# A change to a kernel

A Trainium2 kernel in raw Bass. Each change is traced through the code before it is run; then its result is given, and at the end why.

## The inputs

The reference program's inputs, by name, type and shape:

~~~text
x: float32 [12500, 32]
src: int32 [200000]
dst: int32 [200000]
edge_attr_3: float32 [200000, 3]
edge_attr_5: float32 [200000, 5]
edge_type_86: int32 [200000]
edge_weight1: float32 [200000, 1]
L0_gnn_W: float32 [6, 8, 8]
L1_gnn_weight: float32 [16, 32, 32]
L1_gnn_w_comp: float32 [86, 16]
L1_gnn_self_loop_weight: float32 [32, 32]
L1_gnn_A1_w: float32 [32, 32]
L1_gnn_A1_b: float32 [32]
L1_gnn_A2_w: float32 [32, 32]
L1_gnn_A2_b: float32 [32]
L1_gnn_rel_emb: float32 [86, 32]
~~~

## The kernel

This version passes the check below. Parts that the changes do not touch are left out, as marked.

~~~python
import concourse.bass as bass
from concourse import mybir
from contextlib import ExitStack
import numpy as np
F32 = mybir.dt.float32
I32 = mybir.dt.int32
I16 = mybir.dt.int16
U8 = mybir.dt.uint8
BF16 = mybir.dt.bfloat16
ALU = mybir.AluOpType
ACT = mybir.ActivationFunctionType
AX_X = mybir.AxisListType.X
N, F = 12500, 32
E = 200000
NREL, NBASE = 86, 16
P = 128
M = -(-N // P)
NPAD = M * P
NWIN = NPAD + P
J = 12
GE = P * J
FULL = E // GE
JT = -(-(E - FULL * GE) // P)
NG = FULL + 1
T = FULL * J + JT
EPAD = T * P
WN = 16
JH = J // 2
HW = JH * WN
NCH = 7
MC = M // NCH
MQ = P // F
MU = 3 * MQ
NU = -(-M // MU)
KA = F + 1
KT = KA + NBASE
C0, C1 = 9, 17
PASSES = -(-N // WN)
QS = [[0, 3, 5, 7, 9], [0, 5, 9, 13, 17]]
CQ = [3, 5]
NOWHERE = NWIN + 1
EPS = 1e-5
SUMS0, CENTRED0, SUMS1 = (slice(a * F, (a + 1) * F) for a in range(3))
OUT = [slice(0, 2 * F), SUMS1]
assert NOWHERE < 1 << 15 and NREL <= 1 << 8
assert NCH * MC == M and FULL % 2 == 0 and JT <= JH
def gathers_of_pass(q):
    return len(range(q, NG, 4)) * J - (J - JT if q == FULL % 4 else 0)
class Group:
    def __init__(self, i, r, k):
        self.i, self.r, self.k = i, r, k
        self.b = r % 2
        self.q = r % 4
        self.s = i * 4 + r
        self.tail = isinstance(self.s, int) and self.s == FULL
        self.nj = JT if self.tail else J
    def order(self):
        return self.k * NG + self.s + 1
    def order2(self):
        return self.k * len(range(self.b, NG, 2)) + self.i * 2 + self.r // 2 + 1
    def order4(self):
        return self.k * len(range(self.q, NG, 4)) + self.i + self.r // 4 + 1
    def halves(self):
        return -(-self.nj // JH), min(self.nj, JH) * WN
    def gathers(self):
        if self.tail:
            return gathers_of_pass(self.q)
        return self.i * J + (self.r // 4 + 1) * J
def unit(u):
    return slice(u * MU, min((u + 1) * MU, M))
def wait(eng, sem, n):
    if not isinstance(n, int) or n > 0:
        eng.wait_ge(sem, n)
def over_steps(eng, k, body, lag):
    def step(i, r):
        body([Group(i, r - d, k) if not isinstance(i, int) or 0 <= i * 4 + r - d < NG else None for d in range(lag + 1)])
    for t in range(4):
        step(0, t)
    with eng.Fori(0, FULL // 4 - 1) as i:
        for u in range(4):
            step(i, 4 + u)
    for t in range(FULL // 4 * 4, NG + lag):
        step(0, t)
def all_steps(body, lag):
    for s in range(NG + lag):
        body([Group(0, s - d, 0) if 0 <= s - d < NG else None for d in range(lag + 1)])
def build(nc, x, src_t, dst_t, dnext_t, dst, etype, edge, tile_first, tile_last, group_first, group_last, group_of_tile,
          place_first, ramp, cg, w0, w1, a1b, a2, a2b, relT, wcomp, out):
    h_table = [nc.dram_tensor(f"h_table{n}", (NPAD, F), F32).ap() for n in range(2)]
    dst_short = nc.dram_tensor("dst_short", (EPAD,), I16).ap()
    typ_short = nc.dram_tensor("typ_short", (EPAD,), U8).ap()
    p_table = nc.dram_tensor("p_table", (NWIN, 3 * KA), BF16).ap()
    with ExitStack() as ctx:
        def sb(name, shape, dt=F32):
            return ctx.enter_context(nc.sbuf_tensor(name, shape, dt))
        def sem(name):
            return ctx.enter_context(nc.semaphore(name))
        ps = ctx.enter_context(nc.psum_tensor("ps", [P, 8, 512], F32))
        G_ps = ps[:, 0:2, :]
        ex_ps = ps[:, 2:4, :]
        oT_ps = ps[0:2 * F, 4, :]
        o_ps = ps[0:HW, 5, 0:4 * F].rearrange("p (h o) -> p h o", h=2)
        win_ps = ps[0:3 * F, 6, 0:P]
        agg_ps = [ps[:, b, 0:MC * F].rearrange("p (m f) -> p m f", f=F) for b in range(2)]
        hT_ps = [ps[:, 2 + b, 0:MU // MQ * P] for b in range(2)]
        p_ps = [ps[:, 4 + b, 0:MU * KA] for b in range(2)]
        ramp_sb = sb("ramp_sb", [P, P + 2])
        iota_row, iota_col, node_in_tile = ramp_sb[:, 0:P], ramp_sb[:, P:P + 1], ramp_sb[0:HW, P + 1:P + 2]
        ident = sb("ident", [P, P])
        zero = sb("zero", [P, 3 * KA], BF16)
        eps = sb("eps", [P, 1])
        cg_sb = sb("cg_sb", [P, CQ[0], F])
        w0_sb = sb("w0_sb", [P, CQ[0], F])
        w0c = sb("w0c", [P, CQ[0], 2 * F])
        w0_sum = sb("w0_sum", [P, CQ[0]])
        w1_sb = sb("w1_sb", [P, CQ[1], F])
        a1b_sb = sb("a1b_sb", [F, KA])
        a2_sb = sb("a2_sb", [F, F])
        a2b_sb = sb("a2b_sb", [F, 1])
        relT_sb = sb("relT_sb", [F, NREL])
        relb_sb = sb("relb_sb", [F, NREL])
        p_w4 = sb("p_w4", [P, MQ * KA])
        rel_tab = sb("rel_tab", [NREL, KT])
        rel_left = sb("rel_left", [NREL, KT])
        rel_3 = sb("rel_3", [NREL, 3, KT], BF16)
        X = sb("X", [P, M, F])
        H = sb("H", [P, M, F])
        squares = sb("squares", [P, 2, MC, F])
        row_sum = sb("row_sum", [P, M])
        row_var = sb("row_var", [P, M])
        row_std = sb("row_std", [P, M])
        row_rstd = sb("row_rstd", [P, M])
        hT = sb("hT", [P, 2, MU // MQ * P])
        p_left = sb("p_left", [P, M, KA])
        h0 = p_left[:].rearrange("p m k -> p (m k)")[:, 0:M * F].rearrange("p (m f) -> p m f", f=F)
        h_rows = [h0, H[:]]
        aggT = sb("aggT", [3 * F, NWIN])
        bases = sb("bases", [1, 2, NG], I32)
        node_all = sb("node_all", [P, 2, NG])
        rel_all = sb("rel_all", [P, T])
        rel_group = sb("rel_group", [P, T])
        last_all = sb("last_all", [P, T])
        place = sb("place", [HW, NG, 2])
        span_max = sb("span_max", [1, 2])
        too_wide = sb("too_wide", [1, 2])
        beyond = sb("beyond", [1, 1], I32)
        idx = sb("idx", [P, T], I32)
        coef0 = sb("coef0", [P, 2, J, C0])
        dst_b = sb("dst_b", [P, 2, GE], I16)
        typ_b = sb("typ_b", [NREL, 2, GE], U8)
        p_win = sb("p_win", [P, 2, 3, KA], BF16)
        xg = sb("xg", [P, 4, J, F])
        S = sb("S", [P, 2, J, WN])
        dstT = sb("dstT", [P, J, P], BF16)
        typT = sb("typT", [NREL, J, P], BF16)
        prod = sb("prod", [P, J, F])
        dots = sb("dots", [P, J])
        score = sb("score", [P, J])
        score_r = sb("score_r", [P, J])
        att = sb("att", [P, J])
        coef1 = sb("coef1", [P, 2, J, C1])
        Z = sb("Z", [P, 2, J, C1 * WN])
        R = sb("R", [HW, 2, 2, P])
        G_sb = sb("G_sb", [P, CQ[1], 2, HW])
        oT_sb = sb("oT_sb", [2 * F, 2, HW])
        o_sb = sb("o_sb", [HW, 2, 2 * F])
        room = Z[:].rearrange("p b j z -> p (b j z)").bitcast(I32)
        dst_all, dnext_all, first_all, group_all = (room[:, i * T:(i + 1) * T] for i in range(4))
        scratch = sb("scratch", [P, 5 * NG + 2 * T], I32)
        base_all, place_all = scratch[:, 0:NG], scratch[0:HW, NG:3 * NG].rearrange("p (g h) -> p g h", h=2)
        group_row = [scratch[0:1, (3 + i) * NG:(4 + i) * NG] for i in range(2)]
        tile_row = [scratch[0:1, 5 * NG + i * T:5 * NG + (i + 1) * T] for i in range(2)]
# ... lines 173 to 185 left out
        span_set, span_max_set, wide_set, beyond_set = sem("span_set"), sem("span_max_set"), sem("wide_set"), sem("beyond_set")
        windows_set, place_set = sem("windows_set"), sem("place_set")
        pw_ps_ready, pw_set = sem("pw_ps_ready"), sem("pw_set")
        sum_set, centred_set, squares_set, var_set = sem("sum_set"), sem("centred_set"), sem("squares_set"), sem("var_set")
# ... lines 190 to 199 left out
        class Edge:
            def __init__(self, n):
                self.coef_in = [sem(f"coef_in{n}_{b}") for b in range(2)]
                self.rows_in = [sem(f"rows_in{n}_{b}") for b in range(2)]
                self.pwin_in = [sem(f"pwin_in{n}_{b}") for b in range(2)]
                self.gathered = [sem(f"gathered{n}_{q}") for q in range(4)]
# ... lines 206 to 233 left out
        block = ctx.enter_context(nc.Block())
        def all_passes(eng, passes, restart=None, finish=None):
            passes(0)
            eng.wait_ge(beyond_set, 1)
            too_far = eng.value_load(beyond[0:1, 0:1], min_val=0, max_val=1)
            with eng.If(too_far):
                if restart:
                    restart()
                with eng.Fori(1, PASSES + 1) as k:
                    passes(k)
                if finish:
                    finish()
        @block.sync
        def _(sp):
# ... lines 248 to 266 left out
            def store_h(n, c):
                table = h_table[n].rearrange("(p m) f -> p m f", m=M)
                sp.wait_ge(h_set, n * NCH + c + 1)
                sp.dma_start(table[:, c * MC:(c + 1) * MC, :], h_rows[n][:, c * MC:(c + 1) * MC, :])\
                  .then_inc(h_stored[n], 16)
            def store_p(u):
                table = p_table[0:NPAD, :].rearrange("(p m) k -> p m k", m=M)
                sp.wait_ge(p_set, u + 1)
                sp.dma_start(table[:, unit(u), :], p_rows[:, unit(u)].rearrange("p m a k -> p m (a k)")).then_inc(p_stored, 16)
            def edge_loads(n):
                L = layers[n]
                def tiles(g):
                    return slice(FULL * J, T) if g.tail else bass.ds(g.s * J, J)
                def pass_started(g):
                    if isinstance(g.s, int) and g.s < 2 and not isinstance(g.k, int):
                        sp.wait_ge(L.added, g.k * NG)
                        sp.nop().then_inc(L.load_go, 1)
                        sp.wait_ge(L.moved_on, g.k * 3)
                        sp.nop().then_inc(L.load_go, 1)
                def load_coefs(g):
                    wait(sp, L.Z_set, g.order() * 2 - 4)
                    sp.nop().then_inc(L.load_go, 1)
                    sp.dma_start(coef0[:, g.b, 0:g.nj, :], edge[:, tiles(g), :]).then_inc(L.coef_in[g.b], 16)
                def load_rows(g):
                    b, ne = g.b, g.nj * P
                    edges = slice(FULL * GE, EPAD) if g.tail else bass.ds(g.s * GE, GE)
                    wait(sp, L.typT_set, g.order() - 2)
                    sp.nop().then_inc(L.load_go, 1)
                    sp.dma_start(dst_b[:, b, 0:ne], dst_short[edges].partition_broadcast(P)).then_inc(L.rows_in[b], 16)
                    sp.dma_start(typ_b[:, b, 0:ne], typ_short[edges].partition_broadcast(NREL)).then_inc(L.rows_in[b], 16)
                def load_pwin(g):
                    base = sp.value_load(bases[0:1, n, bass.ds(g.s, 1)], min_val=0, max_val=NPAD)
                    wait(sp, L.ex_done, g.order() - 2)
                    sp.nop().then_inc(L.load_go, 1)
                    sp.dma_start(p_win[:, g.b].rearrange("p a k -> p (a k)"), p_table[bass.ds(base, P), :])\
                      .then_inc(L.pwin_in[g.b], 16)
                def early(g, groups):
                    return isinstance(g.s, int) and isinstance(g.k, int) and g.s < groups
                def loads(g):
                    pass_started(g)
                    if n == 0:
                        load_coefs(g)
                    else:
                        if not early(g, 2):
                            load_rows(g)
                        load_pwin(g)
# ... lines 313 to 342 left out
        def _(pool):
            def edge_gathers(n):
                L = layers[n]
                def gather(g):
                    wait(pool, L.summed, g.order() - 4)
                    pool.nop().then_inc(L.gather_go, 1)
                    for t in range(g.s * J, g.s * J + g.nj):
                        pool.indirect_dma_start(
                            xg[:, g.q, t - g.s * J, :], None, h_table[n],
                            bass.IndirectOffsetOnAxis(ap=idx[:, t:t + 1], axis=0)).then_inc(L.gathered[g.q], 16)
                def one_pass(k):
                    if not isinstance(k, int):
                        pool.wait_ge(L.added, k * NG)
                        pool.nop().then_inc(L.gather_go, 1)
                        pool.inc_swdge_sem(L.gathered, [16 * gathers_of_pass(q) for q in range(4)], mode="sub")
                        pool.nop().then_inc(L.recounted, 1)
                    for s in range(NG):
                        gather(Group(0, s, k))
# ... lines 361 to 367 left out
        def _(pe):
            def turn_agg(rows, c, used, count, done):
                wait(pe, used, count)
                for m in range(MC):
                    at = c * MC + m
                    last = pe.transpose(agg_ps[c % 2][:, m, :], aggT[rows, at:at + M * (P - 1) + 1:M], ident[rows, rows])
                last.then_inc(done, 1)
            def node_tables(u):
                if u < NU:
                    pe.wait_ge(h_set, NCH + -(-unit(u).stop // MC))
                    wait(pe, hT_set, u - 1)
                    for m in range(0, unit(u).stop - u * MU, MQ):
                        four = H[:, u * MU + m:min(u * MU + m + MQ, M), :].rearrange("p m f -> p (m f)")
                        last = pe.transpose(hT_ps[u % 2][0:four.shape[1], m * F:m * F + P], four, ident[:])
                    last.then_inc(h_turned, 1)
                if u >= 1:
                    v = u - 1
                    pe.wait_ge(hT_set, v + 1)
                    wait(pe, p_high_set, v - 1)
                    for m in range(0, unit(v).stop - v * MU, MQ):
                        k = min(MQ, M - v * MU - m)
                        last = pe.matmul(p_ps[v % 2][:, m * KA:(m + k) * KA], hT[0:k * F, v % 2, m * F:m * F + P],
                                         p_w4[0:k * F, 0:k * KA], start=True, stop=True)
                    last.then_inc(p_mm, 1)
            def edge_sums(n):
                L = layers[n]
                qs, cq = QS[n], CQ[n]
                no = OUT[n].stop - OUT[n].start
                weights = w0c if n == 0 else w1_sb
                def attention_rows(g):
                    pe.wait_ge(L.typT_set, g.order())
                    pe.wait_ge(L.pwin_in[g.b], g.order2() * 16)
                    wait(pe, L.coef_set, g.order() - 1)
                    for j in range(g.nj):
                        to = ex_ps[:, j // JH, j % JH * KT:j % JH * KT + KT]
                        for a in range(3):
                            pe.matmul(to, typT[:, j, :], rel_3[:, a, :], start=(a == 0), stop=False)
                        for a in range(3):
                            last = pe.matmul(to[:, 0:KA], dstT[:, j, :], p_win[:, g.b, a, :], start=False, stop=(a == 2))
                    last.then_inc(L.ex_done, 1)
                def project(g):
                    hh, w = g.halves()
                    pe.wait_ge(L.G_set, g.order())
                    wait(pe, L.oT_set, g.order() - 1)
                    for c in range(cq):
                        rows = P if c < cq - 1 else F
                        last = pe.matmul(oT_ps[0:no, 0:hh * w], weights[0:rows, c, :], G_sb[0:rows, c, 0:hh, 0:w],
                                         start=(c == 0), stop=(c == cq - 1))
                    last.then_inc(L.projected, 1)
                def turn(g):
                    hh, w = g.halves()
                    pe.wait_ge(L.oT_set, g.order())
                    wait(pe, L.o_set, g.order() - 1)
                    pe.nop().then_inc(L.turn_go, 1)
                    for h in range(hh):
                        last = pe.transpose(o_ps[0:w, h, 0:no], oT_sb[0:no, h, 0:w], ident[0:no, 0:no])
                    last.then_inc(L.turned, 1)
                def place_rows(g):
                    hh, w = g.halves()
                    pe.wait_ge(L.o_set, g.order())
                    pe.wait_ge(L.R_set, g.order())
                    wait(pe, L.added, g.order() - 1)
                    pe.nop().then_inc(L.turn_go, 1)
                    for h in range(hh):
                        last = pe.matmul(win_ps[OUT[n]], o_sb[0:w, h, 0:no], R[0:w, g.b, h, :], start=(h == 0),
                                         stop=(h == hh - 1), tile_position=(0, OUT[n].start))
                    last.then_inc(L.placed, 1)
                def sum_edges(g, back):
                    wait(pe, L.G_set, g.order() - 1)
                    pe.wait_ge(L.gathered[g.q], g.gathers() * 16)
                    pe.wait_ge(L.Z_set, g.order() * 2 - 1)
                    for j in range(g.nj):
                        if j == JH:
                            pe.wait_ge(L.Z_set, g.order() * 2)
                        bank = G_ps[:, j // JH, 0:cq * HW].rearrange("p (c j n) -> p c j n", c=cq, j=JH)
                        for q in range(4):
                            last = pe.matmul(bank[q * F:(q + 1) * F, 0:qs[q + 1] - qs[q], j % JH, :], xg[:, g.q, j, :],
                                             Z[:, g.b, j, qs[q] * WN:qs[q + 1] * WN], start=True, stop=True,
                                             tile_position=(0, q * F))
                        if j == g.nj - 1:
                            last.then_inc(L.summed, 1)
                        if back and j == min(g.nj, J // 3) - 1:
                            turn(back)
                        if back and j == min(g.nj, 2 * J // 3) - 1:
                            place_rows(back)
                def step(gs):
                    if n == 1 and gs[0]:
                        attention_rows(gs[0])
                    if gs[2]:
                        project(gs[2])
                    if gs[1]:
                        sum_edges(gs[1], gs[2])
                    elif gs[2]:
                        turn(gs[2])
                        place_rows(gs[2])
                def one_pass(k):
                    if not isinstance(k, int):
                        pe.wait_ge(L.recounted, k)
                        over_steps(pe, k, step, 2)
                    else:
                        all_steps(step, 2)
# ... lines 469 to 471 left out
            for q in range(MQ):
                pe.matmul(ps[q * F:(q + 1) * F, 6, 0:KA], a2_sb[:], a1b_sb[:], start=True, stop=True, tile_position=(0, q * F))
            pe.matmul(ps[0:NREL, 7, 0:KA], relb_sb[:], a1b_sb[:], start=True, stop=True).then_inc(pw_ps_ready, 1)
            pe.wait_ge(ident_set, 1)
            pe.wait_ge(w0_set, 3)
# ... lines 477 to 494 left out
        def _(act):
            def node_rows(n, c):
                if c < NCH:
                    act.wait_ge(agg_used if n else centred_set, c + 1)
                    if c >= 2:
                        act.wait_ge(var_set, n * NCH + c - 1)
                    act.activation(squares[:, c % 2], H[:, c * MC:(c + 1) * MC, :], ACT.Square).then_inc(squares_set, 1)
                if c >= 1:
                    act.wait_ge(var_set, n * NCH + c)
                    act.activation(row_std[:, (c - 1) * MC:c * MC], row_var[:, (c - 1) * MC:c * MC], ACT.Sqrt,
                                   bias=eps[:, 0:1], scale=1.0 / F).then_inc(std_set, 1)
            def node_tables(u):
                if u < NU:
                    act.wait_ge(h_turned, u + 1)
                    wait(act, p_mm, u - 1)
                    k, n = min(MQ, M - u * MU) * F, -(-(unit(u).stop - u * MU) // MQ) * P
                    act.activation(hT[0:k, u % 2, 0:n], hT_ps[u % 2][0:k, 0:n], ACT.Copy).then_inc(hT_set, 1)
                if u >= 1:
                    v = u - 1
                    act.wait_ge(p_mm, v + 1)
                    rows = p_ps[v % 2][:, 0:(unit(v).stop - v * MU) * KA].rearrange("p (m k) -> p m k", k=KA)
                    act.activation(p_left[:, unit(v), :], rows, ACT.Copy).then_inc(p_full_set, 1)
                    act.activation(p_rows[:, unit(v), 0, :], rows, ACT.Copy).then_inc(p_high_set, 1)
            def edge_copies(n):
                L = layers[n]
                cq = CQ[n]
                no = OUT[n].stop - OUT[n].start
                def attention(g):
                    act.wait_ge(L.score_set, g.order())
                    act.activation(score_r[:, 0:g.nj], score[:, 0:g.nj], ACT.Relu).then_inc(L.score_r_set, 1)
                    act.wait_ge(L.score_r_set, g.order())
                    act.activation(att[:, 0:g.nj], score_r[:, 0:g.nj], ACT.Tanh, scale=float(F) ** -0.5)\
                       .then_inc(L.att_set, 1)
                def copy_G(g):
                    hh, w = g.halves()
                    act.wait_ge(L.summed, g.order())
                    wait(act, L.projected, g.order() - 1)
                    bank = G_ps[:, 0:hh, 0:cq * HW].rearrange("p h (c w) -> p h c w", c=cq)
                    to = G_sb[:, 0:cq, 0:hh, 0:w].rearrange("p c h w -> p h c w")
                    act.activation(to[0:F, :, cq - 1, :], bank[0:F, :, cq - 1, 0:w], ACT.Copy)
                    act.activation(to[:, :, 0:cq - 1, :], bank[:, :, 0:cq - 1, 0:w], ACT.Copy).then_inc(L.G_set, 1)
                def copy_oT(g):
                    hh, w = g.halves()
                    act.wait_ge(L.projected, g.order())
                    wait(act, L.turned, g.order() - 1)
                    act.activation(oT_sb[0:no, 0:hh, 0:w], oT_ps[0:no, 0:hh * w].rearrange("p (h w) -> p h w", h=hh),
                                   ACT.Copy).then_inc(L.oT_set, 1)
                def copy_o(g):
                    hh, w = g.halves()
                    act.wait_ge(L.turned, g.order())
                    wait(act, L.placed, g.order() - 1)
                    act.activation(o_sb[0:w, 0:hh, 0:no], o_ps[0:w, 0:hh, 0:no], ACT.Copy).then_inc(L.o_set, 1)
                def step(gs):
                    if n == 1 and gs[1]:
                        attention(gs[1])
                    if gs[2]:
                        copy_G(gs[2])
                        copy_oT(gs[2])
                        copy_o(gs[2])
# ... lines 554 to 563 left out
            for q in range(MQ):
                at = slice(q * F, (q + 1) * F)
                act.activation(p_w4[at, q * KA:(q + 1) * KA], ps[at, 6, 0:KA], ACT.Copy).then_inc(pw_set, 1)
            act.activation(rel_tab[:, 0:KA], ps[0:NREL, 7, 0:KA], ACT.Copy).then_inc(pw_set, 1)
            act.wait_ge(short_set, 2)
            act.dma_start(dst_short.rearrange("(p t) -> p t", t=T), dst_16).then_inc(short_stored, 16)
# ... lines 570 to 577 left out
        def _(dve):
            def node_rows(n):
                for c in range(NCH + 2):
                    new, mid, old = (slice(a * MC, (a + 1) * MC) for a in (c, c - 1, c - 2))
                    o = n * NCH + c + 1
                    if n == 1 and c < NCH:
                        dve.wait_ge(centred_turned, c + 1)
                        dve.tensor_tensor(H[:, new, :], H[:, new, :], agg_ps[c % 2], ALU.add).then_inc(agg_used, 1)
                    if 1 <= c <= NCH:
                        dve.wait_ge(squares_set, o - 1)
                        dve.tensor_reduce(row_var[:, mid], squares[:, (c - 1) % 2], AX_X, ALU.add).then_inc(var_set, 1)
                    if n == 0 and c < NCH:
                        dve.wait_ge(x_in[c], 16)
                        dve.tensor_reduce(row_sum[:, new], X[:, new, :], AX_X, ALU.add).then_inc(sum_set, 1)
                    if c >= 2:
                        dve.wait_ge(std_set, o - 2)
                        dve.reciprocal(row_rstd[:, old], row_std[:, old]).then_inc(rstd_set, 1)
                    if n == 0 and c < NCH:
                        dve.wait_ge(sum_set, o)
                        dve.scalar_tensor_tensor(out=H[:, new, :], in0=row_sum[:, new].unsqueeze(2).broadcast_to([P, MC, F]),
                                                 scalar=-1.0 / F, in1=X[:, new, :], op0=ALU.mult, op1=ALU.add)\
                           .then_inc(centred_set, 1)
                    if c >= 2:
                        dve.wait_ge(rstd_set, o - 2)
                        dve.wait_ge(squares_set, o - 2)
                        dve.scalar_tensor_tensor(out=h_rows[n][:, old, :], in0=H[:, old, :], scalar=0.0,
                                                 in1=row_rstd[:, old].unsqueeze(2).broadcast_to([P, MC, F]),
                                                 op0=ALU.max, op1=ALU.mult).then_inc(h_set, 1)
            def split_p(c):
                at = unit(c)
                dve.wait_ge(p_high_set, c + 1)
                dve.tensor_tensor(p_left[:, at, :], p_left[:, at, :], p_rows[:, at, 0, :], ALU.subtract).then_inc(p_left_set, 1)
                dve.wait_ge(p_left_set, c + 1)
                dve.tensor_copy(p_rows[:, at, 1, :], p_left[:, at, :]).then_inc(p_mid_set, 1)
                dve.wait_ge(p_mid_set, c + 1)
                dve.tensor_tensor(p_rows[:, at, 2, :], p_left[:, at, :], p_rows[:, at, 1, :], ALU.subtract).then_inc(p_set, 1)
            def edge_work(n):
                L = layers[n]
                C = C0 if n == 0 else C1
                def tiles(v, g):
                    return v[:, FULL * J:T] if g.tail else v[:, bass.ds(g.s * J, J)]
                def one_hots(g):
                    b, nj, o = g.b, g.nj, g.order()
                    wait(dve, L.Z_set, o * 2 - 4)
                    dve.tensor_tensor(S[:, b, 0:nj, :], tiles(rel_all, g).unsqueeze(2).broadcast_to([P, nj, WN]),
                                      iota_row[:, 0:WN].unsqueeze(1).broadcast_to([P, nj, WN]), ALU.is_equal)\
                       .then_inc(L.S_set, 1)
                    if n == 1:
                        dve.tensor_copy(coef1[:, b, 0:nj, NBASE], tiles(last_all, g)).then_inc(L.last_set, 1)
                        dve.wait_ge(L.rows_in[b], g.order2() * 32)
                        wait(dve, L.ex_done, o - 1)
                        node = node_all[:, n, FULL:NG] if g.tail else node_all[:, n, bass.ds(g.s, 1)]
                        dve.tensor_scalar(dstT[:, 0:nj, :].rearrange("p j e -> p (j e)"), dst_b[:, b, 0:nj * P], node, None,
                                          ALU.is_equal).then_inc(L.dstT_set, 1)
                        dve.wait_ge(L.dstT_set, o)
                        dve.tensor_scalar(typT[:, 0:nj, :].rearrange("p j e -> p (j e)"), typ_b[:, b, 0:nj * P],
                                          iota_col[0:NREL], None, ALU.is_equal).then_inc(L.typT_set, 1)
                def banks(v, nj):
                    return v.rearrange("p (h j) f -> p h j f", j=min(nj, JH))
                def ex_rows(nj):
                    return ex_ps[:, 0:-(-nj // JH), 0:min(nj, JH) * KT].rearrange("p h (j k) -> p h j k", k=KT)
                def scores(g):
                    nj, o = g.nj, g.order()
                    rows = ex_rows(nj)
                    dve.wait_ge(L.gathered[g.q], g.gathers() * 16)
                    dve.wait_ge(L.ex_done, o)
                    dve.tensor_tensor(banks(prod[:, 0:nj, :], nj), banks(xg[:, g.q, 0:nj, :], nj), rows[:, :, :, 0:F],
                                      ALU.mult).then_inc(L.prod_set, 1)
                    dve.wait_ge(L.prod_set, o)
                    dve.tensor_reduce(dots[:, 0:nj], prod[:, 0:nj, :], AX_X, ALU.add).then_inc(L.dots_set, 1)
                    dve.wait_ge(L.dots_set, o)
                    two, jj = "p (h j) -> p h j", min(nj, JH)
                    dve.tensor_tensor(score[:, 0:nj].rearrange(two, j=jj), dots[:, 0:nj].rearrange(two, j=jj),
                                      rows[:, :, :, F], ALU.add).then_inc(L.score_set, 1)
                def coefficients(g):
                    nj = g.nj
                    dve.wait_ge(L.att_set, g.order())
                    dve.tensor_tensor(banks(coef1[:, g.b, 0:nj, 0:NBASE], nj), ex_rows(nj)[:, :, :, KA:KT],
                                      banks(att[:, 0:nj].unsqueeze(2).broadcast_to([P, nj, NBASE]), nj),
                                      ALU.mult).then_inc(L.coef_set, 1)
                def spread(g):
                    b, nj, o = g.b, g.nj, g.order()
                    if n == 0:
                        dve.wait_ge(L.coef_in[b], g.order2() * 16)
                        coef = coef0[:, b, 0:nj, :]
                    else:
                        dve.wait_ge(L.coef_set, o)
                        dve.wait_ge(L.last_set, o)
                        coef = coef1[:, b, 0:nj, :]
                    dve.wait_ge(L.S_set, o)
                    wait(dve, L.summed, o - 2)
                    for lo in range(0, nj, JH):
                        js, k = slice(lo, min(lo + JH, nj)), min(JH, nj - lo)
                        dve.tensor_tensor(Z[:, b, js, 0:C * WN].rearrange("p j (c n) -> p j c n", n=WN),
                                          coef[:, js, :].unsqueeze(3).broadcast_to([P, k, C, WN]),
                                          S[:, b, js, :].unsqueeze(2).broadcast_to([P, k, C, WN]),
                                          ALU.mult).then_inc(L.Z_set, 2 if g.tail else 1)
                    hh, w = g.halves()
                    wait(dve, L.placed, o - 2)
                    at = place[0:w, FULL, 0:hh] if g.tail else place[0:w, bass.ds(g.s, 1), :].rearrange("p a h -> p (a h)")
                    dve.tensor_tensor(R[0:w, b, 0:hh, :], at.unsqueeze(2).broadcast_to([w, hh, P]),
                                      iota_row[0:w].unsqueeze(1).broadcast_to([w, hh, P]), ALU.is_equal)\
                       .then_inc(L.R_set, 1)
                def add(g):
                    base = dve.value_load(bases[0:1, n, bass.ds(g.s, 1)], min_val=0, max_val=NPAD)
                    dve.wait_ge(L.placed, g.order())
                    wait(dve, L.added, g.order() - 1)
                    window = aggT[OUT[n], bass.ds(base, P)]
                    dve.tensor_tensor(window, window, win_ps[OUT[n]], ALU.add).then_inc(L.added, 1)
                def step(gs):
                    if n == 1 and gs[1]:
                        scores(gs[1])
                    if gs[0]:
                        one_hots(gs[0])
                    if n == 1 and gs[1]:
                        coefficients(gs[1])
                    if gs[3]:
                        add(gs[3])
                    if gs[1]:
                        spread(gs[1])
                def restart():
                    dve.wait_ge(L.added, NG)
                    dve.memset(aggT[OUT[n], :], 0.0).then_inc(L.restarted, 1)
                    dve.tensor_scalar(rel_all[:], rel_group[:], float(WN), None, ALU.add).then_inc(L.restarted, 1)
                    dve.tensor_scalar(node_all[:, n, :], node_all[:, n, :], float(-WN), None, ALU.add).then_inc(L.restarted, 1)
                    dve.tensor_scalar(bases[:, n, :], bases[:, n, :], float(-WN), None, ALU.add).then_inc(L.restarted, 1)
                    dve.tensor_copy(place[:].rearrange("p g h -> p (g h)"), node_in_tile.broadcast_to([HW, NG * 2]))\
                       .then_inc(L.restarted, 1)
                    dve.wait_ge(L.restarted, 5)
                def one_pass(k):
                    if not isinstance(k, int):
                        dve.wait_ge(L.added, k * NG)
                        dve.tensor_scalar(rel_all[:], rel_all[:], float(-WN), None, ALU.add).then_inc(L.moved_on, 1)
                        dve.tensor_scalar(node_all[:, n, :], node_all[:, n, :], float(WN), None, ALU.add).then_inc(L.moved_on, 1)
                        dve.tensor_scalar(bases[:, n, :], bases[:, n, :], float(WN), float(NPAD), ALU.add, ALU.min)\
                           .then_inc(L.moved_on, 1)
                        dve.wait_ge(L.moved_on, k * 3)
                        dve.wait_ge(L.recounted, k)
                    over_steps(dve, k, step, 3)
                dve.wait_ge(agg_cleared, 1)
                all_passes(dve, one_pass, restart, lambda: dve.wait_ge(L.added, (PASSES + 1) * NG))
                dve.wait_ge(L.added, NG)
                dve.nop().then_inc(sums_done, 1)
            dve.memset(zero[:], 0.0).then_inc(pad_zero, 1)
            dve.memset(eps[:], EPS).then_inc(eps_set, 1)
            dve.memset(p_w4[:], 0.0).then_inc(p_w4_zero, 1)
            node_rows(0)
            dve.wait_ge(consts_in, 16)
            dve.wait_ge(windows_in, 16 * 12)
            dve.tensor_tensor(rel_all[:], dst_all, first_all, ALU.subtract).then_inc(windows_set, 1)
            dve.tensor_tensor(rel_group[:], dst_all, group_all, ALU.subtract).then_inc(windows_set, 1)
            dve.tensor_tensor(last_all[:], dst_all, dnext_all, ALU.not_equal).then_inc(windows_set, 1)
            for n in range(2):
                dve.tensor_tensor(node_all[:, n, :], base_all, iota_col.broadcast_to([P, NG]), ALU.add)\
                   .then_inc(windows_set, 1)
            dve.tensor_tensor(place[:], place_all, base_all[0:HW].unsqueeze(2).broadcast_to([HW, NG, 2]), ALU.subtract)\
               .then_inc(place_set, 1)
            dve.wait_ge(place_set, 1)
            dve.tensor_scalar(place[:], place[:], node_in_tile, None, ALU.add).then_inc(windows_set, 1)
            dve.tensor_tensor(tile_row[1].bitcast(F32), tile_row[1], tile_row[0], ALU.subtract).then_inc(span_set, 1)
            dve.tensor_tensor(span, group_row[1], group_row[0], ALU.subtract).then_inc(span_set, 1)
            dve.wait_ge(span_set, 2)
            dve.tensor_reduce(span_max[:, 0:1], tile_row[1].bitcast(F32), AX_X, ALU.max).then_inc(span_max_set, 1)
            dve.tensor_reduce(span_max[:, 1:2], span, AX_X, ALU.max).then_inc(span_max_set, 1)
            dve.wait_ge(span_max_set, 2)
            dve.tensor_scalar(too_wide[:, 0:1], span_max[:, 0:1], float(WN), None, ALU.is_ge).then_inc(wide_set, 1)
            dve.tensor_scalar(too_wide[:, 1:2], span_max[:, 1:2], float(P), None, ALU.is_ge).then_inc(wide_set, 1)
            dve.wait_ge(wide_set, 2)
            dve.tensor_tensor(beyond[:], too_wide[:, 0:1], too_wide[:, 1:2], ALU.max).then_inc(beyond_set, 1)
            dve.tensor_tensor(ident[:], iota_row, iota_col.broadcast_to([P, P]), ALU.is_equal).then_inc(ident_set, 1)
            dve.wait_ge(weights_in, 128)
            dve.tensor_tensor(w0c[:, :, 0:F], w0_sb[:], cg_sb[:], ALU.mult).then_inc(w0_set, 1)
            dve.wait_ge(w0_set, 1)
            dve.tensor_reduce(w0_sum[:], w0c[:, :, 0:F], AX_X, ALU.add).then_inc(w0_set, 1)
            dve.wait_ge(w0_set, 2)
            dve.scalar_tensor_tensor(out=w0c[:, :, F:2 * F], in0=w0_sum[:].unsqueeze(2).broadcast_to([P, CQ[0], F]),
                                     scalar=-1.0 / F, in1=w0c[:, :, 0:F], op0=ALU.mult, op1=ALU.add).then_inc(w0_set, 1)
            dve.tensor_scalar(relb_sb[:], relT_sb[:], a2b_sb[:, 0:1], None, ALU.add).then_inc(relb_set, 1)
            dve.wait_ge(pw_set, 1 + MQ)
            dve.tensor_copy(rel_3[:, 0, :], rel_tab[:]).then_inc(rel_3_set, 1)
            dve.wait_ge(rel_3_set, 1)
            dve.tensor_tensor(rel_left[:], rel_tab[:], rel_3[:, 0, :], ALU.subtract).then_inc(rel_left_set, 1)
            dve.wait_ge(rel_left_set, 1)
            dve.tensor_copy(rel_3[:, 1, :], rel_left[:]).then_inc(rel_3_set, 1)
            dve.wait_ge(rel_3_set, 2)
            dve.tensor_tensor(rel_3[:, 2, :], rel_left[:], rel_3[:, 1, :], ALU.subtract).then_inc(rel_3_set, 1)
            dve.wait_ge(words_in, 32)
            dve.tensor_copy(dst_16, dst_words).then_inc(short_set, 1)
            dve.tensor_copy(typ_8, typ_words).then_inc(short_set, 1)
            dve.wait_ge(windows_set, 6)
            edge_work(0)
            dve.wait_ge(h_stored[0], 16 * NCH)
            node_rows(1)
            for u in range(NU):
                split_p(u)
            for c in range(NCH):
                dve.wait_ge(agg_turned, c + 1)
                xc = X[:, c * MC:(c + 1) * MC, :]
                dve.tensor_tensor(xc, xc, agg_ps[c % 2], ALU.add).then_inc(x_set, 1)
            edge_work(1)
            for c in range(NCH):
                dve.wait_ge(agg_turned, NCH + c + 1)
                xc = X[:, c * MC:(c + 1) * MC, :]
                dve.scalar_tensor_tensor(out=xc, in0=agg_ps[c % 2], scalar=0.0, in1=xc,
                                         op0=ALU.max, op1=ALU.add).then_inc(out_set, 1)
def _cg_table():
    import math
# ... lines 785 to 798 left out
    def su2(l1, l2, l3):
        c = np.zeros((2 * l1 + 1, 2 * l2 + 1, 2 * l3 + 1), dtype=np.complex128)
        for m1 in range(-l1, l1 + 1):
            for m2 in range(-l2, l2 + 1):
                if -l3 <= m1 + m2 <= l3:
                    c[m1 + l1, m2 + l2, m1 + m2 + l3] = coeff(l1, m1, l2, m2, l3, m1 + m2)
        return c
    def real(l):
        q = np.zeros((2 * l + 1, 2 * l + 1), dtype=np.complex128)
        for m in range(-l, 0):
            q[l + m, l + abs(m)] = 1 / np.sqrt(2)
            q[l + m, l - abs(m)] = -1j / np.sqrt(2)
        q[l, l] = 1.0
        for m in range(1, l + 1):
            q[l + m, l + abs(m)] = (-1) ** m / np.sqrt(2)
            q[l + m, l - abs(m)] = 1j * (-1) ** m / np.sqrt(2)
        return (-1j) ** l * q
# ... lines 816 to 818 left out
    first = {0: 0, 1: 1, 2: 4}
# ... lines 820 to 828 left out
def _quarters(w, layer):
    w = np.asarray(w)
    to = np.zeros((4, F, CQ[layer], F), w.dtype)
    for q in range(4):
        lo, hi = QS[layer][q:q + 2]
        to[q, :, 0:hi - lo] = w[lo:hi].transpose(1, 0, 2)
    return to.reshape(P, CQ[layer], F)
def kernel(x, src, dst, edge_attr_3, edge_attr_5, edge_type_86, edge_weight1, L0_gnn_W, L1_gnn_weight, L1_gnn_w_comp,
# ... lines 837 to 839 left out
    def pad(a, n, value=0):
        a = np.asarray(a)
        return np.concatenate([a, np.full((n - a.shape[0],) + a.shape[1:], value, a.dtype)])
    def turned(a):
        return a.reshape((T, P) + a.shape[1:]).swapaxes(0, 1)
# ... lines 845 to 853 left out
    arrays = {
# ... lines 855 to 868 left out
        "ramp": np.concatenate([np.tile(steps.T, (P, 1)), steps, steps % WN], axis=1),
# ... lines 870 to 880 left out
    args = [nc.dram_tensor(k, v.shape, mybir.dt.from_np(v.dtype), kind="ExternalInput").ap() for k, v in arrays.items()]
    args.append(nc.dram_tensor("out_0_dram", (N, F), F32, kind="ExternalOutput").ap())
# ... lines 883 to 886 left out
~~~

## The check

Each version is built for the chip and then run in the instruction-level simulator with its race detector on. The run must end, and the outputs must be finite and agree with the reference within bounds. A version can fail by a data race, a semaphore race, a deadlock, NaN or inf, wrong values, a read of memory that it has not written, or a refusal by the build. The simulator fills memory that was never written with NaN and refuses most reads of bytes that still belong to an earlier tile.

## Change 1, to the kernel above

~~~diff
--- before.py
+++ after.py
@@ -101,6 +101,10 @@
         oT_ps = ps[0:2 * F, 4, :]
         o_ps = ps[0:HW, 5, 0:4 * F].rearrange("p (h o) -> p h o", h=2)
         win_ps = ps[0:3 * F, 6, 0:P]
+        S_ps = ps[:, 7, 0:J * WN].rearrange("p (j n) -> p j n", j=J)
+        iota_ps = ps[:, 7, J * WN:J * WN + P]
+        node_ps = ps[:, 7, J * WN + P:J * WN + P + NG]
+        type_ps = ps[0:NREL, 7, J * WN + P + NG:J * WN + P + NG + 1]
         agg_ps = [ps[:, b, 0:MC * F].rearrange("p (m f) -> p m f", f=F) for b in range(2)]
         hT_ps = [ps[:, 2 + b, 0:MU // MQ * P] for b in range(2)]
         p_ps = [ps[:, 4 + b, 0:MU * KA] for b in range(2)]
@@ -136,7 +140,7 @@
         h_rows = [h0, H[:]]
         aggT = sb("aggT", [3 * F, NWIN])
         bases = sb("bases", [1, 2, NG], I32)
-        node_all = sb("node_all", [P, 2, NG])
+        node_all = sb("node_all", [P, NG])
         rel_all = sb("rel_all", [P, T])
         rel_group = sb("rel_group", [P, T])
         last_all = sb("last_all", [P, T])
@@ -150,7 +154,6 @@
         typ_b = sb("typ_b", [NREL, 2, GE], U8)
         p_win = sb("p_win", [P, 2, 3, KA], BF16)
         xg = sb("xg", [P, 4, J, F])
-        S = sb("S", [P, 2, J, WN])
         dstT = sb("dstT", [P, J, P], BF16)
         typT = sb("typT", [NREL, J, P], BF16)
         prod = sb("prod", [P, J, F])
@@ -395,6 +398,7 @@
                 no = OUT[n].stop - OUT[n].start
                 weights = w0c if n == 0 else w1_sb
                 def attention_rows(g):
+                    pe.wait_ge(L.dstT_set, g.order())
                     pe.wait_ge(L.typT_set, g.order())
                     pe.wait_ge(L.pwin_in[g.b], g.order2() * 16)
                     wait(pe, L.coef_set, g.order() - 1)
@@ -614,24 +618,28 @@
             def edge_work(n):
                 L = layers[n]
                 C = C0 if n == 0 else C1
+                node = node_ps if n else node_all[:]
                 def tiles(v, g):
                     return v[:, FULL * J:T] if g.tail else v[:, bass.ds(g.s * J, J)]
+                def nodes(g):
+                    nj = g.nj
+                    wait(dve, L.Z_set, g.order() * 2 - 2)
+                    dve.tensor_tensor(S_ps[:, 0:nj, :], tiles(rel_all, g).unsqueeze(2).broadcast_to([P, nj, WN]),
+                                      iota_ps[:, 0:WN].unsqueeze(1).broadcast_to([P, nj, WN]), ALU.is_equal)\
+                       .then_inc(L.S_set, 1)
                 def one_hots(g):
                     b, nj, o = g.b, g.nj, g.order()
                     wait(dve, L.Z_set, o * 2 - 4)
-                    dve.tensor_tensor(S[:, b, 0:nj, :], tiles(rel_all, g).unsqueeze(2).broadcast_to([P, nj, WN]),
-                                      iota_row[:, 0:WN].unsqueeze(1).broadcast_to([P, nj, WN]), ALU.is_equal)\
-                       .then_inc(L.S_set, 1)
-                    if n == 1:
-                        dve.tensor_copy(coef1[:, b, 0:nj, NBASE], tiles(last_all, g)).then_inc(L.last_set, 1)
-                        dve.wait_ge(L.rows_in[b], g.order2() * 32)
-                        wait(dve, L.ex_done, o - 1)
-                        node = node_all[:, n, FULL:NG] if g.tail else node_all[:, n, bass.ds(g.s, 1)]
-                        dve.tensor_scalar(dstT[:, 0:nj, :].rearrange("p j e -> p (j e)"), dst_b[:, b, 0:nj * P], node, None,
-                                          ALU.is_equal).then_inc(L.dstT_set, 1)
-                        dve.wait_ge(L.dstT_set, o)
-                        dve.tensor_scalar(typT[:, 0:nj, :].rearrange("p j e -> p (j e)"), typ_b[:, b, 0:nj * P],
-                                          iota_col[0:NREL], None, ALU.is_equal).then_inc(L.typT_set, 1)
+                    one = iota_ps[:, 1:2]
+                    dve.tensor_tensor(coef1[:, b, 0:nj, NBASE], tiles(last_all, g), one.broadcast_to([P, nj]), ALU.mult)\
+                       .then_inc(L.last_set, 1)
+                    dve.wait_ge(L.rows_in[b], g.order2() * 32)
+                    wait(dve, L.ex_done, o - 1)
+                    first = node[:, FULL:NG] if g.tail else node[:, bass.ds(g.s, 1)]
+                    dve.tensor_tensor(dstT[:, 0:nj, :].rearrange("p j e -> p (j e)"), dst_b[:, b, 0:nj * P],
+                                      first.broadcast_to([P, nj * P]), ALU.is_equal).then_inc(L.dstT_set, 1)
+                    dve.tensor_tensor(typT[:, 0:nj, :].rearrange("p j e -> p (j e)"), typ_b[:, b, 0:nj * P],
+                                      type_ps.broadcast_to([NREL, nj * P]), ALU.is_equal).then_inc(L.typT_set, 1)
                 def banks(v, nj):
                     return v.rearrange("p (h j) f -> p h j f", j=min(nj, JH))
                 def ex_rows(nj):
@@ -670,13 +678,13 @@
                         js, k = slice(lo, min(lo + JH, nj)), min(JH, nj - lo)
                         dve.tensor_tensor(Z[:, b, js, 0:C * WN].rearrange("p j (c n) -> p j c n", n=WN),
                                           coef[:, js, :].unsqueeze(3).broadcast_to([P, k, C, WN]),
-                                          S[:, b, js, :].unsqueeze(2).broadcast_to([P, k, C, WN]),
+                                          S_ps[:, js, :].unsqueeze(2).broadcast_to([P, k, C, WN]),
                                           ALU.mult).then_inc(L.Z_set, 2 if g.tail else 1)
                     hh, w = g.halves()
                     wait(dve, L.placed, o - 2)
                     at = place[0:w, FULL, 0:hh] if g.tail else place[0:w, bass.ds(g.s, 1), :].rearrange("p a h -> p (a h)")
                     dve.tensor_tensor(R[0:w, b, 0:hh, :], at.unsqueeze(2).broadcast_to([w, hh, P]),
-                                      iota_row[0:w].unsqueeze(1).broadcast_to([w, hh, P]), ALU.is_equal)\
+                                      iota_ps[0:w].unsqueeze(1).broadcast_to([w, hh, P]), ALU.is_equal)\
                        .then_inc(L.R_set, 1)
                 def add(g):
                     base = dve.value_load(bases[0:1, n, bass.ds(g.s, 1)], min_val=0, max_val=NPAD)
@@ -687,8 +695,10 @@
                 def step(gs):
                     if n == 1 and gs[1]:
                         scores(gs[1])
-                    if gs[0]:
+                    if n == 1 and gs[0]:
                         one_hots(gs[0])
+                    if gs[1]:
+                        nodes(gs[1])
                     if n == 1 and gs[1]:
                         coefficients(gs[1])
                     if gs[3]:
@@ -699,7 +709,7 @@
                     dve.wait_ge(L.added, NG)
                     dve.memset(aggT[OUT[n], :], 0.0).then_inc(L.restarted, 1)
                     dve.tensor_scalar(rel_all[:], rel_group[:], float(WN), None, ALU.add).then_inc(L.restarted, 1)
-                    dve.tensor_scalar(node_all[:, n, :], node_all[:, n, :], float(-WN), None, ALU.add).then_inc(L.restarted, 1)
+                    dve.tensor_scalar(node, node, float(-WN), None, ALU.add).then_inc(L.restarted, 1)
                     dve.tensor_scalar(bases[:, n, :], bases[:, n, :], float(-WN), None, ALU.add).then_inc(L.restarted, 1)
                     dve.tensor_copy(place[:].rearrange("p g h -> p (g h)"), node_in_tile.broadcast_to([HW, NG * 2]))\
                        .then_inc(L.restarted, 1)
@@ -708,7 +718,7 @@
                     if not isinstance(k, int):
                         dve.wait_ge(L.added, k * NG)
                         dve.tensor_scalar(rel_all[:], rel_all[:], float(-WN), None, ALU.add).then_inc(L.moved_on, 1)
-                        dve.tensor_scalar(node_all[:, n, :], node_all[:, n, :], float(WN), None, ALU.add).then_inc(L.moved_on, 1)
+                        dve.tensor_scalar(node, node, float(WN), None, ALU.add).then_inc(L.moved_on, 1)
                         dve.tensor_scalar(bases[:, n, :], bases[:, n, :], float(WN), float(NPAD), ALU.add, ALU.min)\
                            .then_inc(L.moved_on, 1)
                         dve.wait_ge(L.moved_on, k * 3)
@@ -727,9 +737,10 @@
             dve.tensor_tensor(rel_all[:], dst_all, first_all, ALU.subtract).then_inc(windows_set, 1)
             dve.tensor_tensor(rel_group[:], dst_all, group_all, ALU.subtract).then_inc(windows_set, 1)
             dve.tensor_tensor(last_all[:], dst_all, dnext_all, ALU.not_equal).then_inc(windows_set, 1)
-            for n in range(2):
-                dve.tensor_tensor(node_all[:, n, :], base_all, iota_col.broadcast_to([P, NG]), ALU.add)\
-                   .then_inc(windows_set, 1)
+            for node in (node_all[:], node_ps):
+                dve.tensor_tensor(node, base_all, iota_col.broadcast_to([P, NG]), ALU.add).then_inc(windows_set, 1)
+            dve.tensor_copy(iota_ps, iota_row).then_inc(windows_set, 1)
+            dve.tensor_copy(type_ps, iota_col[0:NREL]).then_inc(windows_set, 1)
             dve.tensor_tensor(place[:], place_all, base_all[0:HW].unsqueeze(2).broadcast_to([HW, NG, 2]), ALU.subtract)\
                .then_inc(place_set, 1)
             dve.wait_ge(place_set, 1)
@@ -764,7 +775,7 @@
             dve.wait_ge(words_in, 32)
             dve.tensor_copy(dst_16, dst_words).then_inc(short_set, 1)
             dve.tensor_copy(typ_8, typ_words).then_inc(short_set, 1)
-            dve.wait_ge(windows_set, 6)
+            dve.wait_ge(windows_set, 8)
             edge_work(0)
             dve.wait_ge(h_stored[0], 16 * NCH)
             node_rows(1)
~~~

### Trace

1. Hunks in order.
- PSUM: four new views in bank 7: `S_ps`, `iota_ps`, `node_ps`, `type_ps`.
- `node_all` shrinks to `[P, NG]`; SBUF `S` is removed.
- PE `attention_rows` gains `pe.wait_ge(L.dstT_set, g.order())`.
- `edge_work`: `node = node_ps if n else node_all[:]`; new `nodes(g)` writes `S_ps` from `rel_all` and `iota_ps`, waits `Z_set`, increments `S_set`; `one_hots` turns copy and `tensor_scalar` into `tensor_tensor` with PSUM `in1`, and drops `dve.wait_ge(L.dstT_set, o)`.
- `spread` reads `S_ps` and `iota_ps`.
- `step`: `one_hots` only for n == 1; `nodes(gs[1])` added.
- `restart`, `one_pass`: update `node` in place.
- Prologue: DVE writes `node_all`, `node_ps`, `iota_ps`, `type_ps`; the `windows_set` wait goes from 6 to 8.

2. Sizes. GE = 1536, FULL = 130, JT = 3, NG = 131, T = 1563. Bank 7 columns: `S_ps` 0..191, `iota_ps` 192..319, `node_ps` 320..450, `type_ps` 451. That is 452 of 512 fp32 columns, so everything stays in one bank and the views are disjoint.

3. `windows_set` count. Increments: `rel_all`, `rel_group`, `last_all` (3), two `node` writes (5), `iota_ps`, `type_ps` (7), the `place` update (8). The old count was 3 + 2 + 1 = 6, and the new wait of 8 agrees. Waits on `windows_set` in left-out lines are not visible and are not guessed at.

4. Who else uses bank 7? PE has
`pe.matmul(ps[0:NREL, 7, 0:KA], relb_sb[:], a1b_sb[:], start=True, stop=True).then_inc(pw_ps_ready, 1)`
and ACT has
`act.activation(rel_tab[:, 0:KA], ps[0:NREL, 7, 0:KA], ACT.Copy).then_inc(pw_set, 1)`.
Both touch partitions 0..85, quadrants 0 to 2, columns 0..32. The new DVE writes cover columns 192..451 on partitions 0..127 (`type_ps` 0..85), the same bank and quadrants. The Trainium skill, page "PSUM — Partial Sum Buffer", states that any two of the three engines on one bank × quadrant at once collide even on disjoint columns, and that guarding must be by bank, not by address. So each pair needs an order.

5. DVE prologue writes against the PE matmul. DVE program order: `node_ps`, `iota_ps`, `type_ps` writes, then the `place`, span and weight work, then `dve.tensor_scalar(relb_sb[:], ...).then_inc(relb_set, 1)`. The matmul reads `relb_sb`; PE's waits before it sit in left-out lines 469 to 471. The passing code must order the matmul after `relb_set`, since it reads that tile. Is `relb_set` behind the completion of the bank 7 writes, and not only their issue? Between them stands `dve.wait_ge(place_set, 1)`, met by the `place` instruction issued after the bank 7 writes, then waits on `span_set`, `span_max_set`, `wide_set`, `w0_set`. No printed line waits on `windows_set` itself before `relb_set`. The PSUM page calls the VectorE queue strict FIFO. The Trainium skill, page "VectorE: DVE Perf Modes", says one intervening DVE op removes a same-engine stale read, and that an op does not issue until the pipe of the one before empties unless the pair overlaps unheld. Here some fifteen instructions and several completed semaphore waits lie between, so the writes finished before `relb_set` fired. The order holds through later completion on the same engine; this is the thinnest link in the change.

6. ACT read against DVE. The ACT read follows the matmul (`pw_ps_ready`, wait left out in 554 to 563), hence follows the step 5 writes. DVE then has `dve.wait_ge(pw_set, 1 + MQ)` = 5, all four `p_w4` copies plus the `rel_tab` copy, before `edge_work(0)`. The first `S_ps` write, which overlaps columns 0..32, comes after that wait. From there bank 7 is touched by DVE only in the printed lines: `G_ps` 0–1, `ex_ps` 2–3, `oT_ps` 4, `o_ps` 5, `win_ps` 6, `p_ps` 4–5.

7. Does `start=True` harm the constants? It clears written-bits over the bank, not data, and it writes columns 0..32 only. `iota_ps`, `node_ps`, `type_ps` keep their values for engine reads, and no later matmul targets bank 7.

8. Operand legality. One PSUM tensor input at most per DVE instruction: `nodes` (SBUF `rel_all`, PSUM `iota_ps`), `coef1` write (SBUF, PSUM `one`), `dstT`, `typT`, `Z`, `R` each have one; in-place `tensor_scalar(node, node, ...)` has one. PSUM outputs `S_ps`, `iota_ps`, `node_ps`, `type_ps` are fp32, 4-byte as required. `first` uses a register offset into PSUM for a read, in fp32 elements. Partition counts match: `typ_b` 86 with `type_ps` 86, `at` w with `iota_ps[0:w]` w. Int16 and uint8 inputs convert to fp32 exactly.

9. Values. `iota_ps[:, 1:2]` is column 1 of `iota_row`, built from `np.tile(steps.T, (P, 1))`; `ident` from `iota_row == iota_col` and the one-hots use it as 0..127, so the column is 1.0 and the product equals `last_all`. `first` and `type_ps` hold what `node_all[:, 1]` and `iota_col` held. Layer 0 shifts only `node_all`, layer 1 only `node_ps`, as the two planes did.

10. Single-buffered `S_ps`. Each group adds 2 to `Z_set` (two halves, or 2 at once for the tail). Step 1: `nodes` of s = 0, o = 1, wait 0 is skipped; `spread` waits `S_set >= 1`, brings `Z_set` to 2. Step 2: s = 1, o = 2, waits `Z_set >= 2`, the reads of `S_ps` by s = 0, issued earlier on DVE. Middle: s = 65, o = 66, waits 130, `spread` of s = 64 gave 130. Last: s = 130, o = 131, waits 260; writes `S_ps[:, 0:3]`, read as `js` 0..2. Pass k: o = 131k + 1 waits 262k, the total of the earlier passes. Write-after-read and read-after-write both carry a semaphore, and none waits on a later instruction.

11. Moving S one step later: `rel_all` is shifted at pass start after `added >= k * NG`, which follows the last `spread` and so the last `nodes`. `S_set` has `spread` as its printed waiter.

12. Removed `dstT_set` wait. It made `typT_set` imply `dstT_set`. PE now waits on both. SP `load_rows` waits only `typT_set >= order - 2` before overwriting `dst_b[:, b]`, which the `dstT` instruction read. `typT` of group o − 2 follows `wait(dve, L.ex_done, o - 3)`, which covers `dstT` of o − 3 only, not o − 2. So `dstT` of o − 2 reading `dst_b` is ordered before the DMA only through the next DVE instruction's completion, with no semaphore between. First case: s = 2, order 3, waits `typT_set >= 1`, and writes `dst_b[:, 0]` read by `dstT` of s = 0. The passing code placed `dve.wait_ge(L.dstT_set, o)` between two instructions with no shared data, and this chain was its use. Strict FIFO is stated for the queue; completion order for VectorE is not stated, and unheld instructions may overlap. No printed line orders this read before the DMA write.

13. Step 5 reconsidered: by the same standard the bank 7 writes carry only `windows_set`, which nothing printed waits on before `relb_set`, so their completion is not tied to the PE matmul by a semaphore. That link is weaker than step 5 concluded.

14. Weighing. Counts, legality, values and deadlock close. Two unordered pairs remain: DVE writes into bank 7 against the PE matmul and ACT read there, met first but partly dependent on left-out waits, and the `dst_b` read against the `load_rows` DMA, on every schedule in layer 1. Both are data races, so a race report is forecast.

Verdict before the run: it fails with a data race (chance of passing: 36 in 100).

### Result

The version passed the check. It also gave the right result on a Trainium2 chip.

## Why change 1 passed

A near version failed with a data race:

~~~text
PsumBankConflict: PSUM bank conflict (core 0): PE WRITE(ps) and the earlier DVE READ(ps) both use PSUM bank 6, partitions 64-95, and nothing orders them: the earlier instruction is DVE instruction #813 and engine PE is only synchronized with DVE instructions through #806.
Prior Instruction I-54242 : DVE TensorTensor wait:S[ex_done1]>=3 out=[dt.bfloat16@dstT_set:[[1536, 128], [1, 1536]]] in=[dt.int16@dst_b_set+1536:[[3072, 128], [1, 1536]], dt.float32@ps_set+3203:[[4096, 128], [0, 1536]]] op=AluOpType.is_equal  update:S[dstT_set1]++1
[cut]
~~~

From that version to this one (the hunks that bear on the fault; 3 others are left out):

~~~diff
--- before.py
+++ after.py
@@ -102,7 +102,8 @@
         o_ps = ps[0:HW, 5, 0:4 * F].rearrange("p (h o) -> p h o", h=2)
         win_ps = ps[0:3 * F, 6, 0:P]
-        node_ps, type_ps = ps[:, 6, P:P + NG], ps[0:NREL, 6, P + NG:P + NG + 1]
-        S_ps = ps[:, 7, 0:2 * J * WN].rearrange("p (b j n) -> p b j n", b=2, j=J)
-        iota_ps = ps[:, 7, 2 * J * WN:2 * J * WN + P]
+        S_ps = ps[:, 7, 0:J * WN].rearrange("p (j n) -> p j n", j=J)
+        iota_ps = ps[:, 7, J * WN:J * WN + P]
+        node_ps = ps[:, 7, J * WN + P:J * WN + P + NG]
+        type_ps = ps[0:NREL, 7, J * WN + P + NG:J * WN + P + NG + 1]
         agg_ps = [ps[:, b, 0:MC * F].rearrange("p (m f) -> p m f", f=F) for b in range(2)]
         hT_ps = [ps[:, 2 + b, 0:MU // MQ * P] for b in range(2)]
@@ -620,22 +622,23 @@
                 def tiles(v, g):
                     return v[:, FULL * J:T] if g.tail else v[:, bass.ds(g.s * J, J)]
+                def nodes(g):
+                    nj = g.nj
+                    wait(dve, L.Z_set, g.order() * 2 - 2)
+                    dve.tensor_tensor(S_ps[:, 0:nj, :], tiles(rel_all, g).unsqueeze(2).broadcast_to([P, nj, WN]),
+                                      iota_ps[:, 0:WN].unsqueeze(1).broadcast_to([P, nj, WN]), ALU.is_equal)\
+                       .then_inc(L.S_set, 1)
                 def one_hots(g):
                     b, nj, o = g.b, g.nj, g.order()
                     wait(dve, L.Z_set, o * 2 - 4)
-                    dve.tensor_tensor(S_ps[:, b, 0:nj, :], tiles(rel_all, g).unsqueeze(2).broadcast_to([P, nj, WN]),
-                                      iota_ps[:, 0:WN].unsqueeze(1).broadcast_to([P, nj, WN]), ALU.is_equal)\
-                       .then_inc(L.S_set, 1)
-                    if n == 1:
-                        one = iota_ps[:, 1:2]
-                        dve.tensor_tensor(coef1[:, b, 0:nj, NBASE], tiles(last_all, g), one.broadcast_to([P, nj]), ALU.mult)\
-                           .then_inc(L.last_set, 1)
-                        dve.wait_ge(L.rows_in[b], g.order2() * 32)
-                        wait(dve, L.ex_done, o - 1)
-                        first = node[:, FULL:NG] if g.tail else node[:, bass.ds(g.s, 1)]
-                        dve.tensor_tensor(dstT[:, 0:nj, :].rearrange("p j e -> p (j e)"), dst_b[:, b, 0:nj * P],
-                                          first.broadcast_to([P, nj * P]), ALU.is_equal).then_inc(L.dstT_set, 1)
-                        dve.wait_ge(L.dstT_set, o)
-                        dve.tensor_tensor(typT[:, 0:nj, :].rearrange("p j e -> p (j e)"), typ_b[:, b, 0:nj * P],
-                                          type_ps.broadcast_to([NREL, nj * P]), ALU.is_equal).then_inc(L.typT_set, 1)
+                    one = iota_ps[:, 1:2]
+                    dve.tensor_tensor(coef1[:, b, 0:nj, NBASE], tiles(last_all, g), one.broadcast_to([P, nj]), ALU.mult)\
+                       .then_inc(L.last_set, 1)
+                    dve.wait_ge(L.rows_in[b], g.order2() * 32)
+                    wait(dve, L.ex_done, o - 1)
+                    first = node[:, FULL:NG] if g.tail else node[:, bass.ds(g.s, 1)]
+                    dve.tensor_tensor(dstT[:, 0:nj, :].rearrange("p j e -> p (j e)"), dst_b[:, b, 0:nj * P],
+                                      first.broadcast_to([P, nj * P]), ALU.is_equal).then_inc(L.dstT_set, 1)
+                    dve.tensor_tensor(typT[:, 0:nj, :].rearrange("p j e -> p (j e)"), typ_b[:, b, 0:nj * P],
+                                      type_ps.broadcast_to([NREL, nj * P]), ALU.is_equal).then_inc(L.typT_set, 1)
                 def banks(v, nj):
                     return v.rearrange("p (h j) f -> p h j f", j=min(nj, JH))
~~~

The deciding rule comes from the Trainium skill, page "PSUM — Partial Sum Buffer": two engines on one bank × quadrant collide even on disjoint columns. All four new views sit in bank 7 (192 + 128 + 131 + 1 = 452 of 512 columns). In the printed edge loops only DVE touches that bank. `dve.wait_ge(pw_set, 1 + MQ)` puts the prologue's matmul and ACT copy there before the first `S_ps` write.

The near version kept `S_ps` double-buffered (384 + 128 = 512), so `node_ps` went into bank 6 beside `win_ps`. The message's `ps_set+3203` is 6·512 + 131, or `node_ps[:, 3]`, read by the `dstT` instruction of s = 3 (`ex_done1>=3`). Partitions 64-95 are `OUT[1]`, so the PE write is likely `place_rows` of s = 0. That matmul follows a wait on `Z_set` of s = 1, seven DVE instructions earlier, matching #806 against #813. In the original kernel this operand was SBUF `node_all`, and DVE met bank 6 in `add`, under `placed` and `added`.

The message also shows the checker's ordering rule: a wait covers an engine's instructions "through" a number. So `typT_set` covers the preceding `dstT` read of `dst_b`. The skill states FIFO for VectorE but not completion order. The chip result was right; no separate test of that pair is shown.

The trace in hindsight. Step 12 went wrong: "No printed line orders this read before the DMA write." It assumed that an increment on a DVE instruction covers only that instruction. The checker counts it as covering all earlier DVE instructions, so `wait(sp, L.typT_set, g.order() - 2)` orders the `dstT` read, issued directly before `typT`, ahead of the load.

The printed code showed the same pattern on ACT. In `copy_G` the first `act.activation` carries no increment, and PE reads its output after waiting on `G_set` alone, which the detector accepts. Step 12 never compared the two.

Step 13 ("That link is weaker than step 5 concluded") overturned a correct step on the same assumption. The later DVE increment `relb_set`, with completed waits such as `place_set` before it, covers the bank 7 writes for a PE wait on it. That wait is not printed: it is inferred from the matmul reading `relb_sb`, and would stand in the left-out lines 469 to 471. Neither fault of step 14 is reported for the passing version. Step 5's "some fifteen instructions" is thirteen. Steps 2, 4, 6 and 10 stand.

To carry over. When a change drops a wait between two VectorE instructions that share no data, check whether the other engine waits on the later instruction, since the race detector counts that wait as covering the earlier one. When operands move into PSUM, list every engine that touches that bank × quadrant during the loop, not only those columns.
